# A change to a kernel

A Trainium2 kernel in Tile for eight cores. Each change is traced through the code before it is run; then its result is given, and at the end why.

## The inputs

From the reference program:

~~~python
kernel_name = 'mk_cond_seq_d2_seqx_r2_52c14e'
~~~

The reference program's inputs, by name, type and shape, before any split over the cores:

~~~text
x: bfloat16 [8, 512, 512]
cond_1024: bfloat16 [8, 512]
L0_cond_g1: bfloat16 [512]
L0_cond_w_ada1: bfloat16 [1024, 512]
L0_cond_b_ada1: bfloat16 [1024]
L0_cond_w_qkv: bfloat16 [1536, 512]
L0_cond_b_qkv: bfloat16 [1536]
L0_cond_w_proj: bfloat16 [512, 512]
L0_cond_b_proj: bfloat16 [512]
L0_cond_g2: bfloat16 [512]
L0_cond_w_ada2: bfloat16 [1024, 512]
L0_cond_b_ada2: bfloat16 [1024]
L0_cond_w_fc1: bfloat16 [2048, 512]
L0_cond_b_fc1: bfloat16 [2048]
L0_cond_w_fc2: bfloat16 [512, 2048]
L0_cond_b_fc2: bfloat16 [512]
L1_cond_norm1_w: bfloat16 [512]
L1_cond_film1_w: bfloat16 [512, 1024]
L1_cond_film1_b: bfloat16 [1024]
L1_cond_q_w: bfloat16 [512, 512]
L1_cond_q_b: bfloat16 [512]
L1_cond_k_w: bfloat16 [512, 512]
L1_cond_k_b: bfloat16 [512]
L1_cond_v_w: bfloat16 [512, 512]
L1_cond_v_b: bfloat16 [512]
L1_cond_proj_w: bfloat16 [512, 512]
L1_cond_proj_b: bfloat16 [512]
L1_cond_norm2_w: bfloat16 [512]
L1_cond_film2_w: bfloat16 [512, 1024]
L1_cond_film2_b: bfloat16 [1024]
L1_cond_mlp_w1: bfloat16 [512, 2048]
L1_cond_mlp_b1: bfloat16 [2048]
L1_cond_mlp_w2: bfloat16 [2048, 512]
L1_cond_mlp_b2: bfloat16 [512]
~~~

## The kernel

This version passes the check below. Parts that the changes do not touch are left out, as marked.

~~~python
from contextlib import ExitStack
from concourse import mybir
import concourse.bass as bass
AF = mybir.ActivationFunctionType
ALU = mybir.AluOpType
AX = mybir.AxisListType
BF = mybir.dt.bfloat16
F16 = mybir.dt.float16
F32 = mybir.dt.float32
I16 = mybir.dt.int16
ALL8 = ("core_a", "core_b", "hbm")
AB = ("core_a", "core_b")
GROUPS = [list(range(8))]
# ... lines 14 to 34 left out
def kernel(tc, ins, outs):
    nc = tc.nc
    out = outs[0]
    V, S, G, T = nc.vector, nc.scalar, nc.gpsimd, nc.tensor
    ET = mybir.EngineType
    L0 = lambda n: ins["L0_cond_" + n]
    L1 = lambda n: ins["L1_cond_" + n]
    with ExitStack() as es:
        es.enter_context(tc.manual_schedule())
        cp = es.enter_context(tc.sbuf_pool(name="cp", bufs=1))
        wp = es.enter_context(tc.sbuf_pool(name="wp", bufs=1))
        rp = es.enter_context(tc.sbuf_pool(name="rp", bufs=1))
# ... lines 47 to 52 stand in the diff
            return gp.tile([128, n], dt, name="g", tag="g")
        def load(eng, pool, shape, nm, ap):
            t = pool.tile(shape, BF, name=nm)
            eng.dma_start(out=t[:], in_=ap)
            return t
        wa1 = load(nc.sync, st, [128, 512], "wa1", L0("w_ada1")[:, :])
        cc_ = load(nc.scalar, cp, [8, 512], "cond", ins["cond_1024"][:, :])
        wqkv = load(nc.sync, st, [128, 768], "wqkv", L0("w_qkv")[:, :].rearrange("(p j) i -> p (j i)", j=6))
        ba1 = load(nc.scalar, cp, [8, 128], "ba1", L0("b_ada1")[:].partition_broadcast(8))
# ... lines 62 to 68 stand in the diff
            tc.add_manual_dep(dma.ins, inst.ins.name,
                              mybir.DependencyInfo(mybir.DependencyClass.Sync, mybir.DependencyReason.DATA),
                              reason="keep bulk loads behind a small exchange")
        idb = cp.tile([128, 128], BF, name="idb")
        idf = cp.tile([128, 128], F32, name="idf")
        idh = cp.tile([128, 128], F16, name="idh")
        onf = cp.tile([128, 128], F32, name="onf")
        onb = cp.tile([1, 128], BF, name="onb")
        G.memset(idf[:], 0.0)
        G.affine_select(out=idf[:], in_=idf[:], pattern=[[-1, 128]], compare_op=ALU.not_equal, fill=1.0, base=0,
# ... lines 79 to 82 left out
        V.tensor_copy(idh[:], idf[:])
        cnt = cp.tile([1, 6], F32, name="cnt")
        for i, n in enumerate((1024 * 512, 1536 * 512, 1024 * 512, 512 * 512, 2048 * 512, 2048 * 512)):
# ... lines 86 to 90 left out
        p1536 = cp.tile([128, 1], F32, name="p1536")
        V.memset(p1536[:], 1536.0)
# ... lines 93 to 101 left out
        def rstd_of(ss, n):
            ms = sp.tile([128, 4], F32, name="ms", tag="ms")
            G.tensor_scalar(out=ms[:, :n], in0=ss, scalar1=1e-6, scalar2=None, op0=ALU.add)
            rs = sp.tile([128, 4], F32, name="rstd", tag="rstd")
            G.tensor_tensor(out=rs[:, :n], in0=ms[:, :n], in1=mhalf[:, :n], op=ALU.pow)
            return rs
        def quant(xm, dst):
            m = sp.tile([128, 4], F32, name="qm", tag="qm")
            V.tensor_reduce(out=m[:, 0:1], in_=xm, axis=AX.X, op=ALU.max, apply_absolute_value=True)
            V.tensor_scalar(out=m[:, 1:2], in0=m[:, 0:1], scalar1=1e-5, scalar2=1.0 / 127, op0=ALU.max, op1=ALU.mult)
            V.reciprocal(m[:, 2:3], m[:, 1:2])
            y = wk_.tile([128, 512], F16, name="qy", tag="qy", bufs=3)
            V.tensor_scalar(out=y[:], in0=xm, scalar1=m[:, 2:3], scalar2=1536.0, op0=ALU.mult, op1=ALU.add)
            V.tensor_scalar(out=dst, in0=y[:], scalar1=1536.0, scalar2=m[:, 1:2], op0=ALU.subtract, op1=ALU.mult)
        def transpose4(src, dst, eng, pool=None):
            ps = (pool or gps)(BF)
            for k in range(4):
                T.transpose(ps[:, 128 * k:128 * k + 128], src[:, 128 * k:128 * k + 128], idb[:])
            v = ps[:].rearrange("p (k c) -> p k c", c=128)
            if eng is S:
                S.activation(dst, v, AF.Copy)
            else:
                V.tensor_copy(dst, v)
        def modq_a(xnt, A, B, E=V):
            xm = wk_.tile([128, 512], BF, name="xm", tag="xm", bufs=4)
# ... lines 127 to 144 stand in the diff
            V.tensor_tensor(out=xm[:], in0=xm[:], in1=B[:], op=ALU.add)
            xq = wk_.tile([128, 512], BF, name="xq", tag="xq", bufs=3)
            quant(xm[:], xq[:])
            transpose4(xq[:], dst, eng, pool)
        x1a = cp.tile([1, 8, 2], F32, name="x1a")
        x1b = cp.tile([1, 8, 4], F32, name="x1b")
        e1r = st.tile([1, 8, 128], BF, name="e1r")
        e2r = cp.tile([1, 8, 640], BF, name="e2r")
        w1_ = wp.tile([128, 8192], BF, name="w1", tag="w1")
        qkvT = w1_[:, 0:6144].rearrange("p (r f) -> p r f", r=8)
        projT = w1_[:, 6144:8192].rearrange("p (r f) -> p r f", r=8)
        fc1T = wp.tile([128, 8, 1024], BF, name="fc1T", tag="w2")
# ... lines 157 to 169 stand in the diff
                cc.wait_inc(cc.sems[i], inc, acquire=[acq])
            junk = st.tile([128, 1024], BF, name="junk")
            acc = st.tile([128, 2], F32, name="acc")
            accb = st.tile([128, 4], F32, name="accb")
            def sums(a, c0, n, dst, i):
                ps = sps()
                T.matmul(ps[0:1, 0:n], onf[:, 0:1], a[:, 0:n], start=True, stop=True)
                x = st.tile([1, 4], F32, name="x1s%d" % i)
                r = V.tensor_tensor(out=x[:, 0:n], in0=ps[0:1, 0:n], in1=cnt[:, c0:c0 + n], op=ALU.mult)
                share(dst[:], x[:, 0:n], i, dst[:])
                return r
            V.tensor_reduce(out=acc[:, 0:1], in_=wa1[:], axis=AX.X, op=ALU.add, apply_absolute_value=True)
            S.activation(junk[:, 0:768], wqkv[:], AF.Abs, accum_out=acc[:, 1:2])
            cm = st.tile([8, 4], F32, name="cm")
            V.tensor_reduce(out=cm[:, 0:1], in_=cc_[:], axis=AX.X, op=ALU.max, apply_absolute_value=True)
            V.tensor_scalar(out=cm[:, 1:2], in0=cm[:, 0:1], scalar1=1e-5, scalar2=1.0 / 127, op0=ALU.max, op1=ALU.mult)
            V.reciprocal(cm[:, 2:3], cm[:, 1:2])
            sent_a = sums(acc, 0, 2, x1a, 0)
            xt = rp.tile([128, 4, 512], BF, name="xt")
            for t in range(0, 4, 2):
                d = nc.sync.dma_start(out=xt[:, t:t + 2],
                                      in_=ins["x"][0].rearrange("(p t) f -> p t f", t=4)[:, t:t + 2])
                if t == 0:
                    after(d, sent_a)
            wq = load(nc.sync, st, [128, 512], "wq", L1("q_w")[:, :])
# ... lines 195 to 208 stand in the diff
                T.transpose(ps[:, 32 + 8 * k:40 + 8 * k], cc_[:, 128 * k:128 * k + 128], idb[0:8, 0:8])
            S.activation(junk[:], wf1[:], AF.Abs, accum_out=accb[:, 2:3])
            V.tensor_reduce(out=accb[:, 0:1], in_=wa2[:], axis=AX.X, op=ALU.add, apply_absolute_value=True)
            V.tensor_copy(cT[:].rearrange("p a k b -> p (a k b)"), ps[:, 0:64])
            V.tensor_reduce(out=accb[:, 1:2], in_=wpr[:], axis=AX.X, op=ALU.add, apply_absolute_value=True)
            V.tensor_reduce(out=accb[:, 3:4], in_=wf2[:], axis=AX.X, op=ALU.add, apply_absolute_value=True)
            sums(accb, 2, 4, x1b, 1)
            def scales(xr, n, nm):
                ps = sps()
                T.matmul(ps[:, 0:8 * n], onf[0:1, :], xr[:].rearrange("p r f -> p (r f)"), start=True, stop=True)
                isw = cp.tile([128, n], F32, name="isw" + nm)
                sw = cp.tile([128, n], F32, name="sw" + nm)
                V.tensor_reduce(out=isw[:], in_=ps[:, 0:8 * n].rearrange("p (r f) -> p f r", r=8), axis=AX.X,
                                op=ALU.add)
# ... lines 223 to 235 stand in the diff
            def tpevac(ps, nb, dst, eng):
                v = ps[:, 0:128 * nb].rearrange("p (j c) -> p j c", c=128)
                if eng is V:
                    V.tensor_scalar(out=dst, in0=v, scalar1=1536.0, scalar2=None, op0=ALU.subtract)
                else:
                    S.activation(dst, v, AF.Identity, bias=m1536[:, 0:1])
            ssx = st.tile([128, 4], F32, name="ssx")
            for t in range(4):
                S.activation(junk[:, 0:512], xt[:, t], AF.Square, scale=512 ** -0.5, accum_out=ssx[:, t:t + 1])
            iswa, swa = scales(x1a, 2, "a")
            a1T = st.tile([128, 4, 128], BF, name="a1T")
            pa = tpost(tern(wa1, swa[:, 0:1], 512, "a1"), 4)
            yq = tern(wqkv, swa[:, 1:2], 768, "qkv")
            tpevac(pa, 4, a1T[:], V)
            ps = sps()
            for k in range(4):
                T.matmul(ps[0:8, 0:128], cT[:, 0, k], a1T[:, k], start=(k == 0), stop=(k == 3))
            e1 = st.tile([8, 128], BF, name="e1")
            sent_e1 = V.scalar_tensor_tensor(out=e1[:], in0=ps[0:8, 0:128], scalar=iswa[0:8, 0:1], in1=ba1[:],
                                             op0=ALU.mult, op1=ALU.add)
            share(e1r[:], e1[:], 2, e1r[:], rearrange="R (S p) f -> S p R f")
            qkvS = st.tile([128, 768], BF, name="qkvS")
            tpevac(tpost(yq, 6), 6, qkvS[:].rearrange("p (c j) -> p j c", j=6), V)
            rx = rstd_of(ssx[:], 4)
            share(qkvT, qkvS[:], 3, w1_[:, 0:6144])
# ... lines 261 to 263 left out
            for nm, src, n in (
                ("bqk", L0("b_qkv")[0:1024], 8), ("bf1", L0("b_fc1")[:], 16), ("mb1", L1("mlp_b1")[:], 16),
                ("n1", L1("norm1_w")[:], 4), ("n2", L1("norm2_w")[:], 4), ("qb", L1("q_b")[:], 4),
                ("vb", L1("v_b")[:], 4),
            ):
                d = nc.sync.dma_start(out=stg[r0:r0 + n, :], in_=src.rearrange("(r c) -> r c", c=128))
                if r0 == 0:
                    after(d, sent_e1)
                rows[nm] = r0
# ... lines 273 to 306 stand in the diff
                a = cp.tile([128, 512], BF, name="modA" + nm)
                V.scalar_tensor_tensor(out=a[:], in0=ps[:], scalar=1.0, in1=gb[:], op0=ALU.add, op1=ALU.mult)
                ps = pool()
                T.matmul(ps[:], onb[0:1, :], er[:, 4:8, 0:128], start=True, stop=True)
                b = cp.tile([128, 512], BF, name="modB" + nm)
                if eng is S:
                    S.activation(b[:], ps[:], AF.Copy)
# ... lines 314 to 338 stand in the diff
            kT = rp.tile([128, 4, 512], BF, name="kT", tag="d")
            vv = rp.tile([128, 4, 512], BF, name="vv", tag="e")
            isa = lambda i: iswa[:, i:i + 1]
            isb = lambda i: iswb[:, i:i + 1]
            def proj_q(g, hf):
                tk = slice(256 * hf, 256 * hf + 256)
                ps = gps(n=256)
                for k in range(4):
                    T.matmul(ps[:], WQ[:, k, 128 * g:128 * g + 128], xdT[:, k, tk], start=(k == 0), stop=(k == 3))
                V.tensor_scalar(out=qT[:, g, tk], in0=ps[:], scalar1=isa(1), scalar2=col("bqk", g), op0=ALU.mult,
                                op1=ALU.add)
            def proj_k(g):
                ps = gps()
                for k in range(4):
                    T.matmul(ps[:], WQ[:, k, 512 + 128 * g:640 + 128 * g], xdT[:, k], start=(k == 0), stop=(k == 3))
                    if k == 1:
# ... lines 355 to 417 stand in the diff
            yield
            fcol = []
            for i, nm in ((0, "n1"), (1, "n2")):
                ps = gps()
                for r in range(8):
                    T.matmul(ps[:, r:r + 1], e2r[:, r, 128 + 128 * i:256 + 128 * i], onb[0:1, 0:1], start=True,
                             stop=True)
                f = cp.tile([128, 8], F32, name="fcol%d" % i)
                V.scalar_tensor_tensor(out=f[:, 0:4], in0=ps[:, 0:4], scalar=1.0, in1=vec[:, rows[nm]:rows[nm] + 4],
                                       op0=ALU.add, op1=ALU.mult)
                V.tensor_copy(f[:, 4:8], ps[:, 4:8])
                fcol.append(f)
                yield
            ps = gps()
            T.matmul(ps[:], onb[0:1, :], e2r[:, 0:2, 384:640], start=True, stop=True)
            bvp = cp.tile([128, 512], BF, name="bvp")
            V.tensor_copy(bvp[:], ps[:])
            ucol = cp.tile([128, 4], F32, name="ucol")
            V.tensor_copy(ucol[:].rearrange("p (h t) -> p h t", h=2), aw[:, 0:2, 256:258])
            late.update(A2=A2, B2=B2, fcol=fcol, bvp=bvp, ucol=ucol)
        late = {}
        res = es.enter_context(tc.sbuf_pool(name="res", bufs=10, reuse_waits="tile"))
        oT = [rp.tile([128, 4, 256], BF, name="oT%d" % i, tag="f%d" % i) for i in range(2)]
        zs = [cp.tile([128, 256], BF, name="zs%d" % i) for i in range(2)]
        odT = rp.tile([128, 4, 512], BF, name="odT", tag="a")
        x1, x2, x3 = [None] * 4, [None] * 4, [None] * 4
        xdT2 = rp.tile([128, 4, 512], BF, name="xdT2", tag="b")
        SC0 = 32 ** -0.5
        def sumsq(x):
            j = wk_.tile([128, 512], BF, name="sqj", tag="qj")
            ss = sp.tile([128, 1], F32, name="ss", tag="ss")
            S.activation(j[:], x[:], AF.Square, scale=512 ** -0.5, accum_out=ss[:])
            return rstd_of(ss[:], 1)
        def attn_out(t, pool):
            hf, tk = t // 2, slice(128 * (t % 2), 128 * (t % 2) + 128)
            pz = pool(BF)
            T.transpose(pz[:, 0:128], zs[hf][:, tk], idb[:])
# ... lines 455 to 458 left out
            G.tensor_tensor(out=xb[:], in0=xt[:, t], in1=bpb[:], op=ALU.add)
            rz = sp.tile([128, 4, 4], F32, name="rz", tag="rz")
            zv = pz[:, 0:128].rearrange("p (h r) -> p r h", h=4)
            V.reciprocal(rz[:, :, 0:2], zv[:, 0:4, 2:4])
            V.reciprocal(rz[:, :, 2:4], zv[:, 0:4, 0:2])
            ot = wk_.tile([128, 512], BF, name="ot", tag="ot")
            V.tensor_tensor(out=ot[:].rearrange("p (a d) -> p a d", d=32), in0=ps[:].rearrange("p (a d) -> p a d", d=32),
                            in1=rz[:].rearrange("p g h -> p (g h)").unsqueeze(2).to_broadcast([128, 16, 32]),
                            op=ALU.mult)
            V.tensor_tensor(out=ot[:], in0=ot[:], in1=bvb[:], op=ALU.add)
            oq = wk_.tile([128, 512], BF, name="oq", tag="oq")
            quant(ot[:], oq[:])
            yield
            transpose4(oq[:], odT[:, :, 128 * t:128 * t + 128], V, pool)
            yield
# ... lines 474 to 477 left out
            V.scalar_tensor_tensor(out=x1[t][:], in0=ps[:], scalar=isb(1), in1=xb[:], op0=ALU.mult, op1=ALU.add)
            yield
            rs = sumsq(x1[t])
            yield
            xn1 = wk_.tile([128, 512], BF, name="xn1", tag="xn1")
            V.tensor_scalar(out=xn1[:], in0=x1[t][:], scalar1=rs[:, 0:1], scalar2=None, op0=ALU.mult)
            G.tensor_tensor(out=x1[t][:], in0=x1[t][:], in1=bf2b[:], op=ALU.add)
            xm = modq_a(xn1[:], late["A2"], late["B2"])
            xq = wk_.tile([128, 512], BF, name="xq", tag="xq", bufs=3)
# ... lines 487 to 495 stand in the diff
        P = {}
        def scores(e):
            hf, g, kp, pr = units[e]
            sc = ap_.tile([128, 2, 2, 256], F32, name="sc", tag="sc")
            for kt in range(2):
                for j in range(2):
                    h = 32 * (2 * pr + j)
                    k0 = 128 * (2 * kp + kt)
                    T.matmul(sc[:, j, kt], kT[h:h + 32, g, k0:k0 + 128], qT[h:h + 32, g, 256 * hf:256 * hf + 256],
                             start=True, stop=True)
            P[e] = pp.tile([128, 2, 2, 256], BF, name="pt", tag="pt")
            S.activation(P[e][:], sc[:], AF.Exp, scale=SC0)
        pacc = {}
        def av(e):
            hf, g, kp, pr = units[e]
            if kp == 0 and pr == 0:
                pacc["o"] = op_.tile([128, 256], F32, name="po", tag="po")
                if g == 0:
                    pacc["z"] = op_.tile([128, 256], F32, name="pz", tag="pz")
            po, pz = pacc["o"], pacc["z"]
            for k2 in range(2):
                kt = 2 * kp + k2
                for j in range(2):
                    h = 2 * pr + j
                    T.matmul(po[32 * h:32 * h + 32, :], vv[:, kt, 128 * g + 32 * h:128 * g + 32 * h + 32], P[e][:, j, k2],
                             start=(kt == 0), stop=(kt == 3))
                for j in range(2):
                    z = 32 * ((2 * pr + j + 2) % 4)
                    T.matmul(pz[z:z + 32, :], selz[:, g], P[e][:, j, k2], start=(kt == 0 and g == 0),
                             stop=(kt == 3 and g == 3))
            if (kp, pr) == (1, 1):
                V.tensor_copy(oT[hf][:, g], po[:])
                if g == 3:
                    V.tensor_copy(zs[hf][:], pz[:])
        nrm = cp.tile([16, 4], F32, name="nrm")
        def norms(src, n, i, c):
# ... lines 532 to 534 left out
            V.tensor_reduce(out=nrm[:, i:i + 1], in_=ps[:, 0:n], axis=AX.X, op=ALU.max)
        sqs = {}
        def square(src, g, c):
            if (src, g) not in sqs:
                sqs[src, g] = pp.tile([128, 512], BF, name="sq", tag="sq", bufs=8)
            G.tensor_tensor(out=sqs[src, g][:, c], in0=(qT, kT)[src][:, g, c], in1=(qT, kT)[src][:, g, c], op=ALU.mult)
        def guard_flag(hf):
            c = slice(256 * hf, 256 * hf + 256)
            norms(0, 256, 0, c)
            yield
            if hf == 0:
                norms(1, 512, 1, slice(0, 512))
                yield
            V.tensor_tensor(out=nrm[:, 2:3], in0=nrm[:, 0:1], in1=nrm[:, 1:2], op=ALU.mult)
            ps = gp.tile([1, 16], F32, name="g", tag="g")
            T.transpose(ps[:], nrm[:, 2:3], idf[0:16, 0:16])
            V.tensor_reduce(out=nrm[0:1, 3:4], in_=ps[:], axis=AX.X, op=ALU.max)
            flag = cp.tile([1, 1], mybir.dt.int32, name="flag%d" % hf)
            V.tensor_scalar(out=flag[:], in0=nrm[0:1, 3:4], scalar1=64.0 * 64.0 * 32.0, scalar2=None, op0=ALU.is_gt)
            late["flag", hf] = flag
        def true_max(hf):
# ... lines 556 to 558 left out
            with tc.If(fl > 0, preferred_fallthrough_block=False):
                V.memset(zs[hf][:], 1.0)
                with tc.For_i(0, 4) as g, tc.For_i(0, 2) as t:
                    qg = fb.tile([128, 128], BF, name="qg", tag="qg")
                    V.tensor_copy(qg[:], flat(qT)[:, bass.ds(g * 512 + t * 128 + 256 * hf, 128)])
                    kg = fb.tile([128, 512], BF, name="kg", tag="kg")
                    V.tensor_copy(kg[:], flat(kT)[:, bass.ds(g * 512, 512)])
                    vg = fb.tile([128, 4, 128], BF, name="vg", tag="vg")
                    V.tensor_copy(vg[:], vv[:, :, bass.ds(g * 128, 128)])
                    og = fb.tile([128, 128], BF, name="og", tag="og")
                    for h in range(4):
                        hp = slice(32 * h, 32 * h + 32)
                        ps = gps()
                        T.matmul(ps[:], qg[hp, :], kg[hp, :], start=True, stop=True)
                        m = fb.tile([128, 4], F32, name="fm", tag="fm")
                        V.tensor_reduce(out=m[:, 0:1], in_=ps[:], axis=AX.X, op=ALU.max)
                        V.tensor_scalar(out=m[:, 1:2], in0=m[:, 0:1], scalar1=-SC0, scalar2=None, op0=ALU.mult)
                        p = fb.tile([128, 512], BF, name="fp", tag="fp")
                        S.activation(p[:], ps[:], AF.Exp, bias=m[:, 1:2], scale=SC0, accum_out=m[:, 2:3])
                        V.reciprocal(m[:, 3:4], m[:, 2:3])
                        V.tensor_scalar(out=p[:], in0=p[:], scalar1=m[:, 3:4], scalar2=None, op0=ALU.mult)
                        pT = fb.tile([128, 4, 128], BF, name="fpT", tag="fpT")
                        transpose4(p[:], pT[:], V)
                        po = gps(n=128)
                        for kt in range(4):
                            T.matmul(po[hp, :], vg[:, kt, 32 * h:32 * h + 32], pT[:, kt], start=(kt == 0),
                                     stop=(kt == 3))
                        V.tensor_copy(og[hp, :], po[hp, :])
                    V.tensor_copy(flat(oT[hf])[:, bass.ds(g * 256 + t * 128, 128)], og[:])
        def seq(*fs):
            for f in fs:
                r = f()
                if r is not None:
                    yield from r
# ... lines 593 to 607 stand in the diff
                26: [o1], 27: [o0], 28: [o1], 29: [o0, o1]}
        n = len(units)
        for e in range(n):
            hf, g, kp, pr = units[e]
            if e == 14:
                proj_q(0, 1)
                square(0, 0, qb)
            if e + 1 < n:
# ... lines 616 to 626 stand in the diff
            if e == 26:
                gB = guard_flag(1)
                next(gB)
            if e == 28:
                next(gB, None)
        av(n - 1)
        for f in (fillB, o0, o1):
            for _ in f:
                pass
        true_max(1)
        att.close()
        A2, B2, fcol, bvp, ucol = (late[k] for k in ("A2", "B2", "fcol", "bvp", "ucol"))
        g6 = es.enter_context(tc.psum_pool(name="g6", bufs=6, reuse_waits="tile"))
        hp_ = es.enter_context(tc.sbuf_pool(name="hp", bufs=1, reuse_waits="tile"))
# ... lines 641 to 647 left out
        def fc(hf, W, src, bias, scale, absmax):
            tk = slice(256 * hf, 256 * hf + 256)
            hT[hf] = hp_.tile([128, 16, 256], BF, name="hT", tag="hT%d" % hf)
            if absmax:
                tr = trs[hf] = hp_.tile([128, 4, 256], BF, name="tr", tag="tr", bufs=2)
            for j in range(16):
# ... lines 654 to 656 left out
                if scale is None:
                    S.activation(hT[hf][:, j], ps[:], AF.Gelu, bias=col(bias, j))
                else:
                    S.activation(hT[hf][:, j], ps[:], AF.Gelu, bias=col(bias, j), scale=scale)
                if absmax and j % 4 == 3:
                    ab = tr
                    if j > 3:
                        ab = hp_.tile([128, 4, 256], BF, name="ab", tag="ab", bufs=2)
# ... lines 665 to 724 left out
        def l1_tt(hf):
            tk = slice(256 * hf, 256 * hf + 256)
            for g in range(4):
# ... lines 728 to 731 left out
                S.activation(TT[:, g, tk], ps[:], AF.Identity, bias=ucol[:, g:g + 1])
        def l1_vp(t):
# ... lines 734 to 737 left out
            S.activation(vp[:, t], ps[:], AF.Copy)
            G.tensor_tensor(out=x2[t][:], in0=x2[t][:], in1=bvp[:], op=ALU.add)
        def l1_attn(t):
# ... lines 741 to 743 left out
            sc = 512 ** -0.5
            m = sp.tile([128, 4], F32, name="am", tag="am")
            V.tensor_reduce(out=m[:, 0:1], in_=ps[:], axis=AX.X, op=ALU.max)
            V.tensor_scalar(out=m[:, 1:2], in0=m[:, 0:1], scalar1=-sc, scalar2=None, op0=ALU.mult)
            p = wk_.tile([128, 512], BF, name="p1", tag="p1")
            S.activation(p[:], ps[:], AF.Exp, bias=m[:, 1:2], scale=sc, accum_out=m[:, 2:3])
            yield
            V.reciprocal(m[:, 3:4], m[:, 2:3])
            pT = wk_.tile([128, 4, 128], BF, name="pT", tag="pT")
            transpose4(p[:], pT[:], V)
            yield
            po = gps6()
            for kt in range(4):
                T.matmul(po[:], pT[:, kt], vp[:, kt], start=(kt == 0), stop=(kt == 3))
            x3[t] = res.tile([128, 512], F32, name="res", tag="res")
            V.scalar_tensor_tensor(out=x3[t][:], in0=po[:], scalar=m[:, 3:4], in1=x2[t][:], op0=ALU.mult, op1=ALU.add)
        def mlp1_out(t):
            hf, i = t // 2, t % 2
            ps = gps6()
            for j in range(16):
                T.matmul(ps[:], hT[hf][:, j, 128 * i:128 * i + 128], m2[:, j], start=(j == 0), stop=(j == 15))
                if j % 4 == 3:
# ... lines 766 to 779 stand in the diff
                for g, at in others:
                    for a in at:
                        if a == i:
                            next(g, None)
                i += 1
            for g, at in others:
                for a in at:
                    if a >= i:
                        next(g, None)
        o2, o3 = attn_out(2, gps6), attn_out(3, gps6)
        next(o2)
        next(o3)
        go(fc(0, F1, xdT2, "bf1", isb(2), True), (o2, (5, 7, 8, 10, 15)), (o3, (7, 9, 10, 13, 16)))
        for f in (o2, o3):
            for _ in f:
                pass
        for h in range(2):
            nc.sync.dma_start(out=m1[:, :, 1024 * h:1024 * h + 1024],
                              in_=L1("mlp_w1")[:, 1024 * h:1024 * h + 1024].rearrange("(k p) f -> p k f", p=128))
        hA, hB = hquant(0), hquant(1)
        go(fc(1, F1, xdT2, "bf1", isb(2), True), (hA, (0, 2, 3, 4, 5, 6, 7)))
        for _ in hA:
            pass
        for h in range(2):
            nc.sync.dma_start(out=m2[:, 8 * h:8 * h + 8],
                              in_=L1("mlp_w2")[1024 * h:1024 * h + 1024, :].rearrange("(k p) f -> p k f", p=128))
        go(fc2(0), (hB, (0, 1, 2, 2, 3, 3, 3)))
        for _ in hB:
            pass
        fm = [filmed(x2[0], 0, hT1, fcol[0])]
        go(fc2(1), (fm[0], (0, 2)))
        fm.append(filmed(x2[1], 1, hT1, fcol[0]))
        go(fc2(2), (fm[0], (0,)), (fm[1], (0, 2)))
        fm.append(filmed(x2[2], 2, hT1, fcol[0]))
        go(fc2(3), (fm[1], (0,)), (fm[2], (0, 2)))
        fm.append(filmed(x2[3], 3, hT1, fcol[0]))
        next(fm[3])
        for _ in fm[0], fm[1]:
            for _ in _:
                pass
        l1_tt(0)
        for _ in fm[2]:
# ... lines 822 to 824 left out
        for _ in fm[3]:
# ... lines 826 to 858 left out
        for _ in mlp1_out(0):
            pass
        for _ in mlp1_out(1):
            pass
        for _ in fc(1, m1, hT2, "mb1", None, False):
            pass
        for _ in mlp1_out(2):
            pass
        for _ in mlp1_out(3):
            pass
~~~

## The check

Each version is built for the chip and then run in the instruction-level simulator with its race detector on. The run must end, and the outputs must be finite and agree with the reference within bounds. A version can fail by a data race, a semaphore race, a deadlock, NaN or inf, wrong values, a read of memory that it has not written, or a refusal by the build. The simulator fills memory that was never written with NaN and refuses most reads of bytes that still belong to an earlier tile. Tile gives a tile its slot at its first write; tiles of one tag take their slots in the order in which the code first writes them, while other ready work may be reordered; a deadlock over slots is found when the kernel is built. The race detector takes semaphore waits and drains, with what follows from them, as order. Queue order serves between TensorE's matmuls and transposes, except in the row-tile case below; on another engine it does not order a compute instruction's write after an earlier compute instruction's read, whatever the distance. It also counts as data races, when nothing orders them, two engines on one PSUM bank and 32-partition quadrant, reads included; two matmuls from different row tiles of one tiling mode into one bank and quadrant; and two Pool instructions in which different Q7 cores both read or both write the same 16 partitions, the cores being counted from each operand's start partition. A wait on an engine's compute instruction covers its earlier compute instructions. Most reads of SBUF or PSUM bytes last written under another tensor's name are refused, padding included.

## Change 1, to the kernel above

~~~diff
--- before.py
+++ after.py
@@ -47,6 +47,10 @@
         sp = es.enter_context(tc.sbuf_pool(name="sp", bufs=8))
         wk_ = es.enter_context(tc.sbuf_pool(name="wk", bufs=2))
         gp = es.enter_context(tc.psum_pool(name="gp", bufs=2))
+        att = ExitStack()
+        ap_ = att.enter_context(tc.psum_pool(name="ap", bufs=2))
+        op_ = att.enter_context(tc.psum_pool(name="op", bufs=1))
+        s2 = es.enter_context(tc.sbuf_pool(name="s2", bufs=1))
         ss_ = ExitStack()
         st = ss_.enter_context(tc.sbuf_pool(name="st", bufs=1))
         def gps(dt=F32, n=512):
@@ -62,7 +66,7 @@
         wa2 = load(nc.sync, st, [128, 512], "wa2", L0("w_ada2")[:, :])
         wpr = load(nc.sync, st, [128, 256], "wpr", L0("w_proj")[:, :].rearrange("(p j) i -> p (j i)", j=2))
         wf1 = load(nc.sync, st, [128, 1024], "wf1", L0("w_fc1")[:, :].rearrange("(p j) i -> p (j i)", j=8))
-        wf2 = load(nc.sync, st, [128, 1024], "wf2", L0("w_fc2")[:, :].rearrange("(p j) i -> p (j i)", j=4))
+        wf2 = load(nc.sync, s2, [128, 1024], "wf2", L0("w_fc2")[:, :].rearrange("(p j) i -> p (j i)", j=4))
         def brow(nm, ap):
             return load(nc.sync, cp, [128, 512], nm, ap.partition_broadcast(128))
         def after(dma, inst):
@@ -127,18 +131,6 @@
             E.tensor_tensor(out=xm[:], in0=xnt, in1=A[:], op=ALU.mult)
             E.tensor_tensor(out=xm[:], in0=xm[:], in1=B[:], op=ALU.add)
             return xm
-        def modq_b(xm):
-            m = sp.tile([128, 4], F32, name="qm", tag="qm")
-            V.tensor_reduce(out=m[:, 0:1], in_=xm[:], axis=AX.X, op=ALU.max, apply_absolute_value=True)
-            V.tensor_scalar(out=m[:, 1:2], in0=m[:, 0:1], scalar1=1e-5, scalar2=1.0 / 127, op0=ALU.max, op1=ALU.mult)
-            V.reciprocal(m[:, 2:3], m[:, 1:2])
-            y = wk_.tile([128, 512], F16, name="qy", tag="qy", bufs=3)
-            S.activation(y[:], xm[:], AF.Identity, scale=m[:, 2:3], bias=p1536[:, 0:1])
-            return y, m
-        def modq_c(y, m):
-            xq = wk_.tile([128, 512], BF, name="xq", tag="xq", bufs=3)
-            V.tensor_scalar(out=xq[:], in0=y[:], scalar1=1536.0, scalar2=m[:, 1:2], op0=ALU.subtract, op1=ALU.mult)
-            return xq
         def modq(xnt, A, B, dst, eng, pool=None):
             xm = wk_.tile([128, 512], BF, name="xm", tag="xm", bufs=4)
             V.tensor_tensor(out=xm[:], in0=xnt, in1=A[:], op=ALU.mult)
@@ -157,13 +149,18 @@
         fc2T = wp.tile([128, 8, 1024], BF, name="fc2T", tag="w3")
         aw = wp.tile([128, 8, 520], BF, name="aw")
         xdT = rp.tile([128, 4, 512], BF, name="xdT", tag="b")
-        with ss_, tc.psum_pool(name="stp", bufs=6) as stp, tc.collective(
+        turn = [0]
+        def sps(dt=F32, n=512):
+            turn[0] += 1
+            pool, tag = ((ap_, "sc"), (op_, "po"), (ap_, "sc"), (op_, "pz"))[turn[0] % 4]
+            return pool.tile([128, n], dt, name="sps", tag=tag)
+        cstack = ExitStack()
+        cc = cstack.enter_context(tc.collective(
             replica_groups=GROUPS,
             shared_outs=[x1a[:], x1b[:], e1r[:], e2r[:], w1_[:], fc1T[:], fc2T[:], aw[:]],
             sems=9,
-        ) as cc:
-            def sps(dt=F32, n=512):
-                return stp.tile([128, n], dt, name="sps", tag="sps")
+        ))
+        with ss_:
             def share(dst, src, i, acq, **kw):
                 kw = kw or dict(repeat="R p f -> S p R f")
                 inc = cc.remote_dma_broadcast_einops(dst, src, remote_sem=cc.sems[i], **kw)
@@ -195,14 +192,14 @@
             wv = load(nc.sync, st, [128, 512], "wv", L1("v_w")[:, :])
             g1b = brow("g1b", L0("g1")[:])
             wk = load(nc.sync, st, [128, 2, 512], "wk", L1("k_w")[:, :].rearrange("(t p) d -> p t d", p=128))
-            wpj = load(nc.sync, st, [128, 4, 256], "wpj", L1("proj_w")[:, :].rearrange("(k p) o -> p k o", p=128))
-            fl1 = load(nc.sync, st, [128, 4, 128], "fl1", L1("film1_w")[:, :].rearrange("(k p) o -> p k o", p=128))
-            fl2 = load(nc.sync, st, [128, 4, 128], "fl2", L1("film2_w")[:, :].rearrange("(k p) o -> p k o", p=128))
+            wpj = load(nc.sync, s2, [128, 4, 256], "wpj", L1("proj_w")[:, :].rearrange("(k p) o -> p k o", p=128))
+            fl1 = load(nc.sync, s2, [128, 4, 128], "fl1", L1("film1_w")[:, :].rearrange("(k p) o -> p k o", p=128))
+            fl2 = load(nc.sync, s2, [128, 4, 128], "fl2", L1("film2_w")[:, :].rearrange("(k p) o -> p k o", p=128))
             cqh = st.tile([8, 512], F16, name="cqh")
             cq = st.tile([8, 512], BF, name="cq")
             V.tensor_scalar(out=cqh[:], in0=cc_[:], scalar1=cm[:, 2:3], scalar2=1536.0, op0=ALU.mult, op1=ALU.add)
             V.tensor_scalar(out=cq[:], in0=cqh[:], scalar1=1536.0, scalar2=cm[:, 1:2], op0=ALU.subtract, op1=ALU.mult)
-            cT = st.tile([128, 2, 4, 8], BF, name="cT")
+            cT = s2.tile([128, 2, 4, 8], BF, name="cT")
             ps = sps(BF)
             for k in range(4):
                 T.transpose(ps[:, 8 * k:8 * k + 8], cq[:, 128 * k:128 * k + 128], idb[0:8, 0:8])
@@ -223,13 +220,13 @@
                 V.tensor_scalar(out=isw[:], in0=isw[:], scalar1=1e-5, scalar2=None, op0=ALU.max)
                 V.reciprocal(sw[:], isw[:])
                 return isw, sw
-            def tern(w, sc, n, nm):
-                y = st.tile([128, n], F16, name="y" + nm)
+            def tern(w, sc, n, nm, pool=st):
+                y = pool.tile([128, n], F16, name="y" + nm)
                 V.tensor_scalar(out=y[:], in0=w[:], scalar1=sc, scalar2=1536.0, op0=ALU.mult, op1=ALU.add)
                 V.tensor_scalar(out=y[:], in0=y[:], scalar1=1537.0, scalar2=1535.0, op0=ALU.min, op1=ALU.max)
                 return y
             def tpost(y, nb):
-                ps = stp.tile([128, 1024], F16, name="sps", tag="sps")
+                ps = sps(F16, 1024)
                 for j in range(nb):
                     T.transpose(ps[:, 128 * j:128 * j + 128], y[:, 128 * j:128 * j + 128], idh[:])
                 return ps
@@ -273,34 +270,28 @@
                 r0 += n
             bb = {}
             for nm, ap in (("ba2", L0("b_ada2")), ("fb1", L1("film1_b")), ("fb2", L1("film2_b"))):
-                bb[nm] = load(nc.sync, st, [8, 128], nm, ap[:].partition_broadcast(8))
-            pbh = load(nc.sync, st, [8, 256], "pbh", L1("proj_b")[:].partition_broadcast(8))
+                bb[nm] = load(nc.sync, s2, [8, 128], nm, ap[:].partition_broadcast(8))
+            pbh = load(nc.sync, s2, [8, 256], "pbh", L1("proj_b")[:].partition_broadcast(8))
             g2b = brow("g2b", L0("g2")[:])
             bvb = brow("bvb", L0("b_qkv")[1024:1536])
             bpb = brow("bpb", L0("b_proj")[:])
             bf2b = brow("bf2b", L0("b_fc2")[:])
             mb2b = brow("mb2b", L1("mlp_b2")[:])
             def tpb(srcs, nm):
-                ps = stp.tile([128, 1024], BF, name="sps", tag="sps")
+                ps = sps(BF, 1024)
                 for j, s in enumerate(srcs):
                     T.transpose(ps[:, 128 * j:128 * j + 128], s, idb[:])
-                r = st.tile([128, 128 * len(srcs)], BF, name=nm)
+                r = s2.tile([128, 128 * len(srcs)], BF, name=nm)
                 S.activation(r[:], ps[:, 0:128 * len(srcs)], AF.Copy)
                 return r
             blk = lambda w, k: w[:, 128 * k:128 * k + 128]
             wqT = tpb([blk(wq, k) for k in range(4)], "wqT")
             wvT = tpb([blk(wv, k) for k in range(4)], "wvT")
-            xn = rp.tile([128, 4, 512], BF, name="xn", tag="a")
-            for t in range(4):
-                S.activation(xn[:, t], xt[:, t], AF.Copy, scale=rx[:, t:t + 1])
             iswb, swb = scales(x1b, 4, "b")
             projS = st.tile([128, 256], BF, name="projS")
             ypr = tern(wpr, swb[:, 1:2], 256, "pr")
+            ppr = tpost(ypr, 2)
             ya2 = tern(wa2, swb[:, 0:1], 512, "a2")
-            yf1 = tern(wf1, swb[:, 2:3], 1024, "f1")
-            ppr = tpost(ypr, 2)
-            tpevac(ppr, 2, projS[:].rearrange("p (c j) -> p j c", j=2), S)
-            share(projT, projS[:], 4, w1_[:, 6144:8192])
             def modrows(er, gb, nm, pool, eng):
                 ps = pool()
                 T.matmul(ps[:], onb[0:1, :], er[:, 0:4, 0:128], start=True, stop=True)
@@ -314,25 +305,59 @@
                 else:
                     V.tensor_copy(b[:], ps[:])
                 return a, b
-            def fin(t, xq):
-                transpose4(xq[:], xdT[:, :, 128 * t:128 * t + 128], S)
-            A1, B1 = modrows(e1r, g1b, "1", sps, S)
+            xn = rp.tile([128, 4, 512], BF, name="xn", tag="a")
+            for t in range(2):
+                S.activation(xn[:, t], xt[:, t], AF.Copy, scale=rx[:, t:t + 1])
+            A1, B1 = modrows(e1r, g1b, "1", gps, S)
+            for t in (3, 2):
+                S.activation(xn[:, t], xt[:, t], AF.Copy, scale=rx[:, t:t + 1])
+            tpevac(ppr, 2, projS[:].rearrange("p (c j) -> p j c", j=2), S)
+            share(projT, projS[:], 4, w1_[:, 6144:8192])
             pa2 = tpost(ya2, 4)
-            a2T = st.tile([128, 4, 128], BF, name="a2T")
+            a2T = s2.tile([128, 4, 128], BF, name="a2T")
             tpevac(pa2, 4, a2T[:], S)
             wkT = tpb([wk[:, t, 128 * k:128 * k + 128] for k in range(4) for t in range(2)], "wkT")
-            pf1 = tpost(yf1, 8)
-            xm3 = modq_a(xn[:, 3], A1, B1, G)
-            xm = [modq_a(xn[:, t], A1, B1) for t in range(2)]
-            ym = [modq_b(xm[0])]
-            ym.append(modq_b(xm[1]))
-            xm.append(modq_a(xn[:, 2], A1, B1))
-            fin(0, modq_c(*ym[0]))
-            ym.append(modq_b(xm[2]))
-            fin(1, modq_c(*ym[1]))
-            ym.append(modq_b(xm3))
-            fin(2, modq_c(*ym[2]))
-            fin(3, modq_c(*ym[3]))
+            xm = [wk_.tile([128, 512], BF, name="xm", tag="xm", bufs=4) for _ in range(4)]
+            mq = [sp.tile([128, 3, 2], F32, name="mq", tag="mq") for _ in range(2)]
+            ym = [None] * 4
+            def mul_a(t, E=V):
+                E.tensor_tensor(out=xm[t][:], in0=xn[:, t], in1=A1[:], op=ALU.mult)
+            def add_b(t, E=V):
+                E.tensor_tensor(out=xm[t][:], in0=xm[t][:], in1=B1[:], op=ALU.add)
+            def amax(t):
+                V.tensor_reduce(out=mq[t // 2][:, 0, t % 2:t % 2 + 1], in_=xm[t][:], axis=AX.X, op=ALU.max,
+                                apply_absolute_value=True)
+            def step(p):
+                V.tensor_scalar(out=mq[p][:, 1], in0=mq[p][:, 0], scalar1=1e-5, scalar2=1.0 / 127, op0=ALU.max,
+                                op1=ALU.mult)
+            def inv(p):
+                V.reciprocal(mq[p][:, 2], mq[p][:, 1])
+                for t in (2 * p, 2 * p + 1):
+                    ym[t] = wk_.tile([128, 512], F16, name="qy", tag="qy", bufs=3)
+                    S.activation(ym[t][:], xm[t][:], AF.Identity, scale=mq[p][:, 2, t % 2:t % 2 + 1], bias=p1536[:, 0:1])
+            def fin(t):
+                xq = wk_.tile([128, 512], BF, name="xq", tag="xq", bufs=3)
+                V.tensor_scalar(out=xq[:], in0=ym[t][:], scalar1=1536.0, scalar2=mq[t // 2][:, 1, t % 2:t % 2 + 1],
+                                op0=ALU.subtract, op1=ALU.mult)
+                transpose4(xq[:], xdT[:, :, 128 * t:128 * t + 128], S)
+            mul_a(3, G)
+            add_b(3, G)
+            mul_a(0)
+            mul_a(1)
+            add_b(0)
+            add_b(1)
+            amax(0)
+            amax(1)
+            step(0)
+            mul_a(2)
+            inv(0)
+            add_b(2)
+            amax(2)
+            amax(3)
+            fin(0)
+            step(1)
+            fin(1)
+            inv(1)
             WQ = qkvT.rearrange("p (k h) c -> p k (h c)", h=2)
             WP = projT.rearrange("p (k h) c -> p k (h c)", h=2)
             qT = rp.tile([128, 4, 512], BF, name="qT", tag="c")
@@ -355,63 +380,83 @@
                         yield
                 V.tensor_scalar(out=kT[:, g], in0=ps[:], scalar1=isa(1), scalar2=col("bqk", 4 + g), op0=ALU.mult,
                                 op1=ALU.add)
-            def proj_v(t):
-                ps = sps()
+            def proj_v(t, ps):
                 for k in range(4):
                     T.matmul(ps[:], xdT[:, k, 128 * t:128 * t + 128], WQ[:, k, 1024:1536], start=(k == 0),
                              stop=(k == 3))
-                return ps
-            ps = sps(BF)
+            def evac_v(t, ps):
+                V.tensor_scalar(out=vv[:, t], in0=ps[:], scalar1=isa(1), scalar2=None, op0=ALU.mult)
+            ps = gps(BF)
             T.transpose(ps[:, 0:56], stg[:], idb[0:56, 0:56])
             vec = cp.tile([128, 56], F32, name="vec")
             V.tensor_copy(vec[:], ps[:, 0:56])
             vqb = cp.tile([128, 8], BF, name="vqb")
             V.tensor_copy(vqb[:], ps[:, 48:56])
             col = lambda nm, i: vec[:, rows[nm] + i:rows[nm] + i + 1]
+            vps = [op_.tile([128, 512], F32, name="vps", tag=tg) for tg in ("po", "pz")]
+            proj_v(0, vps[0])
+            fin(2)
+            proj_v(1, vps[1])
+            fin(3)
             proj_q(0, 0)
+            evac_v(0, vps[0])
             for _ in proj_k(0):
                 pass
+            yf1 = tern(wf1, swb[:, 2:3], 1024, "f1")
+            evac_v(1, vps[1])
             fc1S = st.tile([128, 1024], BF, name="fc1S")
-            tpevac(pf1, 8, fc1S[:].rearrange("p (c j) -> p j c", j=8), S)
+            tpevac(tpost(yf1, 8), 8, fc1S[:].rearrange("p (c j) -> p j c", j=8), S)
             share(fc1T[:], fc1S[:], 6, fc1T[:])
-            for t in range(4):
-                ps = proj_v(t)
-                V.tensor_scalar(out=vv[:, t], in0=ps[:], scalar1=isa(1), scalar2=None, op0=ALU.mult)
-            e2 = st.tile([8, 640], BF, name="e2")
-            ps = sps()
+            for t, tg in ((2, "po"), (3, "pz")):
+                ps = op_.tile([128, 512], F32, name="vps", tag=tg)
+                proj_v(t, ps)
+                evac_v(t, ps)
+        def exchange2():
+            e2 = s2.tile([8, 640], BF, name="e2")
+            ps = gps()
             for k in range(4):
                 T.matmul(ps[0:8, 0:128], cT[:, 0, k], a2T[:, k], start=(k == 0), stop=(k == 3))
             V.scalar_tensor_tensor(out=e2[:, 0:128], in0=ps[0:8, 0:128], scalar=iswb[0:8, 0:1], in1=bb["ba2"][:],
                                    op0=ALU.mult, op1=ALU.add)
-            for i, (fw, fb) in enumerate(((fl1, "fb1"), (fl2, "fb2"))):
-                ps = sps()
+            ps = gps()
+            for i, (fw, fb_) in enumerate(((fl1, "fb1"), (fl2, "fb2"))):
                 for k in range(4):
-                    T.matmul(ps[0:8, 0:128], cT[:, 1, k], fw[:, k], start=(k == 0), stop=(k == 3))
-                V.tensor_tensor(out=e2[:, 128 + 128 * i:256 + 128 * i], in0=ps[0:8, 0:128], in1=bb[fb][:], op=ALU.add)
-            vrep = st.tile([128, 4, 8], BF, name="vrep")
+                    T.matmul(ps[0:8, 128 * i:128 * i + 128], cT[:, 1, k], fw[:, k], start=(k == 0), stop=(k == 3))
+                V.tensor_tensor(out=e2[:, 128 + 128 * i:256 + 128 * i], in0=ps[0:8, 128 * i:128 * i + 128],
+                                in1=bb[fb_][:], op=ALU.add)
+            vrep = s2.tile([128, 4, 8], BF, name="vrep")
             V.tensor_copy(vrep[:], vqb[:, 4:8].unsqueeze(2).to_broadcast([128, 4, 8]))
-            ps = sps()
+            yield
+            ps = gps()
             for k in range(4):
                 T.matmul(ps[0:8, 0:256], vrep[:, k], wpj[:, k], start=(k == 0), stop=(k == 3))
             V.tensor_tensor(out=e2[:, 384:640], in0=ps[0:8, 0:256], in1=pbh[:], op=ALU.add)
             share(e2r[:], e2[:], 5, e2r[:], rearrange="R (S p) f -> S p R f")
-            fc2S = st.tile([128, 2, 512], BF, name="fc2S")
-            tpevac(tpost(tern(wf2, swb[:, 3:4], 1024, "f2"), 8), 8, fc2S[:].rearrange("p k (c j) -> p j k c", j=4), S)
+        def share_fc2():
+            yf2 = tern(wf2, swb[:, 3:4], 1024, "f2", s2)
+            yield
+            fc2S = s2.tile([128, 2, 512], BF, name="fc2S")
+            ps = gps(F16, 1024)
+            for j in range(8):
+                T.transpose(ps[:, 128 * j:128 * j + 128], yf2[:, 128 * j:128 * j + 128], idh[:])
+            tpevac(ps, 8, fc2S[:].rearrange("p k (c j) -> p j k c", j=4), V)
             share(fc2T[:], fc2S[:].rearrange("p k f -> p (k f)"), 7, fc2T[:])
-            aws = st.tile([128, 520], BF, name="aws")
+        def share_aw():
+            aws = s2.tile([128, 520], BF, name="aws")
             G.memset(aws[:, 258:264], 0.0)
-            ps = sps()
+            ps = gps()
             for k in range(4):
                 T.matmul(ps[:, 0:256], blk(wqT, k), wkT[:, 256 * k:256 * k + 256], start=(k == 0), stop=(k == 3))
             for t in range(2):
                 for k in range(4):
                     T.matmul(ps[:, 256 + t:257 + t], wkT[:, 256 * k + 128 * t:256 * k + 128 * t + 128], vqb[:, k:k + 1],
                              start=(k == 0), stop=(k == 3))
-            S.activation(aws[:, 0:258], ps[:, 0:258], AF.Copy)
-            ps = sps()
+            V.tensor_copy(aws[:, 0:258], ps[:, 0:258])
+            yield
+            ps = gps()
             for k in range(4):
                 T.matmul(ps[:, 0:256], blk(wvT, k), wpj[:, k], start=(k == 0), stop=(k == 3))
-            S.activation(aws[:, 264:520], ps[:, 0:256], AF.Copy)
+            V.tensor_copy(aws[:, 264:520], ps[:, 0:256])
             share(aw[:], aws[:], 8, aw[:])
         def second_rows():
             A2, B2 = modrows(e2r, g2b, "2", gps, V)
@@ -487,9 +532,6 @@
             quant(xm[:], xq[:])
             yield
             transpose4(xq[:], xdT2[:, :, 128 * t:128 * t + 128], V, pool)
-        att = ExitStack()
-        ap_ = att.enter_context(tc.psum_pool(name="ap", bufs=2, reuse_waits="tile"))
-        op_ = att.enter_context(tc.psum_pool(name="op", bufs=1, reuse_waits="tile"))
         pp = att.enter_context(tc.sbuf_pool(name="pp", bufs=4, reuse_waits="tile"))
         fb = att.enter_context(tc.sbuf_pool(name="fb", bufs=1, reuse_waits="tile"))
         units = [(hf, g, kp, pr) for hf in range(2) for g in range(4) for kp in range(2) for pr in range(2)]
@@ -593,15 +635,17 @@
                 yield
         scores(0)
         qa, qb = slice(0, 256), slice(256, 512)
-        fill = {}
-        fillA = seq(*sum(([lambda g=g: proj_k(g), lambda g=g: (proj_q(g, 0), square(0, g, qa), square(1, g, qb),
-                                                                square(1, g, qa))[0]]
-                          for g in range(1, 4)), []),
-                    second_rows, lambda: guard_flag(0))
+        rows2 = second_rows()
+        def kq(g):
+            yield from proj_k(g)
+            yield
+            proj_q(g, 0)
+            square(0, g, qa)
+            square(1, g, slice(0, 512))
+        fillA = seq(lambda: kq(1), lambda: exchange2(), lambda: kq(2), share_fc2, lambda: kq(3), share_aw,
+                    lambda: guard_flag(0))
         square(0, 0, qa)
         square(1, 0, slice(0, 512))
-        for g in range(1, 4):
-            pass
         fillB = seq(*[lambda g=g: (proj_q(g, 1), square(0, g, qb))[0] for g in range(1, 4)])
         o0, o1 = attn_out(0, gps), attn_out(1, gps)
         plan = {16: [o0, o1], 17: [fillB], 18: [fillB], 20: [o0], 21: [o0], 22: [o1, o0], 23: [o1, fillB], 24: [o1], 25: [o0],
@@ -616,11 +660,15 @@
                 scores(e + 1)
             if e < 16:
                 next(fillA, None)
+            if e in (13, 14, 15):
+                next(rows2, None)
             if e > 0:
                 av(e - 1)
             if e == 16:
-                for _ in fillA:
-                    pass
+                for f in (fillA, rows2):
+                    for _ in f:
+                        pass
+                cstack.close()
                 true_max(0)
             for f in plan.get(e, ()):
                 next(f, None)
@@ -766,14 +814,15 @@
                     yield
             ot = wk_.tile([128, 512], BF, name="fo", tag="fo")
             V.tensor_tensor(out=ot[:], in0=ps[:], in1=x3[t][:], op=ALU.add)
-            ga = hp_.tile([128, 8, 512], BF, name="ga", tag="ga", bufs=2)
-            with tc.collective(replica_groups=GROUPS, shared_outs=[ga[:]], sems=1) as c2:
-                inc = c2.remote_dma_broadcast_einops(ga[:], ot[:], remote_sem=c2.sems[0],
+            ga = gab[:, t % 2]
+            with tc.collective(replica_groups=GROUPS, shared_outs=[ga], sems=1) as c2:
+                inc = c2.remote_dma_broadcast_einops(ga, ot[:], remote_sem=c2.sems[0],
                                                      repeat="R p f -> S p R f")
-                c2.wait_inc(c2.sems[0], inc, acquire=[ga[:]])
-            nc.sync.dma_start(out=out.rearrange("b (p t) f -> p b t f", t=4)[:, :, t], in_=ga[:])
+                c2.wait_inc(c2.sems[0], inc, acquire=[ga])
+            nc.sync.dma_start(out=out.rearrange("b (p t) f -> p b t f", t=4)[:, :, t], in_=ga)
         m1 = wp.tile([128, 4, 2048], BF, name="m1", tag="w1")
         m2 = wp.tile([128, 16, 512], BF, name="m2", tag="w2")
+        gab = wp.tile([128, 2, 8, 512], BF, name="gab", tag="w3")
         def go(main, *others):
             i = 0
             for _ in main:
~~~

### Trace

1. Hunks in order.
   - Pools: `ap_` and `op_` (PSUM) move ahead of `st`, without `reuse_waits`. A new SBUF pool `s2` is added. `wf2` goes to `s2`.
   - `modq_b` and `modq_c` are removed.
   - `sps` now rotates over tags `po`, `sc`, `pz`, `sc`. The nine-semaphore collective moves to `cstack`.
   - `wpj`, `fl1`, `fl2`, `cT`, `bb`, `pbh`, `a2T`, the `tpb` results and others move to `s2`. `tern` gains a `pool` argument, and `tpost` uses `sps`.
   - The first modulation becomes `mul_a`, `add_b`, `amax`, `step`, `inv`, `fin`, with `mq` of [128,3,2].
   - V projections use tags `po` and `pz`. Exchange 2, the fc2 share and the aw share become generators outside `ss_`.
   - `fillA` is rebuilt with `kq`, `rows2` is driven at e = 13, 14, 15, and `cstack.close()` is at e = 16.
   - The output gathers use `gab`, in `wp` tag `w3`.

2. PSUM space. `gp` has 2 banks. `sc` is 2*2*256*4 = 4096 bytes, so 2 banks times 2 buffers is 4. `po` and `pz` are one bank each. The sum is 8 banks of 2 KiB, exactly the size that the Trainium skill's PSUM page gives. `sps(F16, 1024)` and `sps(BF, 1024)` are 2048 bytes, one bank. After `att.close()`, `g6` takes the 6 freed banks. This fits.

3. Does a single-buffer tag get held across the next tile of the same tag? `turn` gives 1 to `po`, 2 to `sc`, 3 to `pz`, 4 to `sc`. `ppr = tpost(ypr, 2)` is live across `modrows(e1r, g1b, "1", gps, S)`, but that call uses `gps`, so no `sps` tile intervenes before `tpevac(ppr, ...)`. `vps[0]` and `vps[1]` sit in `po` and `pz`; both `evac_v` calls come before the `tpost(yf1, 8)` tile and before the t = 2, 3 tiles. No cycle shows here.

4. Do the late generators read `st` tiles after `ss_` has closed? `exchange2` reads `cT`, `a2T`, `fl1`, `fl2`, `bb`, `wpj`, `pbh`, all in `s2`, and `vqb` in `cp`. `share_fc2` reads `wf2` in `s2` and passes `s2` to `tern`. `share_aw` reads `wqT`, `wvT`, `wkT`, `wpj`, in `s2`. None is in `st`. The collective is still open until e = 16, and every share has been issued by then.

5. First modulation. `amax(0)`, `amax(1)` write columns 0 and 1 of `mq[0][:, 0]`, `step(0)` writes row 1, and `inv(0)` writes row 2 and `ym[0]`, `ym[1]`. `qy` has 3 buffers: `inv(1)` asks for two more after `fin(0)` and `fin(1)`. `amax(3)` follows `add_b(3, G)`. All parts of `mq` are written before they are read. The all-G ops are elementwise in SBUF, which GpSimd may access.

6. The attention schedule. Who writes `qT` and `kT` for group g, and when? `units` nests hf, g, kp, pr with 4 units per g, so unit 4 starts g = 1, unit 8 starts g = 2, unit 12 starts g = 3. `scores(e)` reads `qT[h:h + 32, g, 256 * hf:256 * hf + 256]` and `kT[h:h + 32, g, ...]`. In the loop, `scores(e + 1)` is printed before `if e < 16: next(fillA, None)`. So `scores(8)` runs in trip 7, after the `next` calls of trips 0 to 6 only.

7. Count the yields. `proj_k` yields once, at k == 1. `kq` adds one bare `yield` after `yield from proj_k(g)`, then does `proj_q(g, 0)` and the squares. `seq` yields after each entry, since its `yield` stands at the indentation of `r = f()`. `exchange2` and `share_fc2` have one yield each of their own.
   - trip 0: `proj_k(1)`, k = 0, 1.
   - trip 1: rest of `proj_k(1)`, writing `kT[:, 1]`.
   - trip 2: `proj_q(1, 0)`.
   - trip 3: first part of `exchange2`.
   - trip 4: its rest.
   - trip 5: first half of `proj_k(2)`.
   - trip 6: its rest, writing `kT[:, 2]`.
   - trip 7: `proj_q(2, 0)`, writing `qT[:, 2, 0:256]`.
   - trips 8, 9: `share_fc2`.
   - trip 10: first half of `proj_k(3)`.
   - trip 11: rest, writing `kT[:, 3]`.
   - trip 12: `proj_q(3, 0)`.

8. Test against the readers. `scores(4)` in trip 3 follows the writes of trips 1 and 2: good. `scores(8)` in trip 7 comes before that trip's `next(fillA)`, so `qT[:, 2, 0:256]` has no writer yet. Is there another one? `proj_q(0, 0)` writes group 0 only, `fillB` holds `proj_q(g, 1)`, which is the other half and starts at e = 17. Nothing else printed writes it. `scores(12)` in trip 11 similarly precedes the trip 11 write of `kT[:, 3]` and the trip 12 write of `qT[:, 3, 0:256]`.

9. Could reordering save it? Dependencies follow the traced accesses: a write traced after a read is held behind that read, so `proj_q(2, 0)` cannot supply it. The old list put `proj_q(2, 0)` in trip 5 and `proj_q(3, 0)` in trip 8, ahead of trips 7 and 11, which confirms the count. Two trips were inserted for `exchange2`, one for each bare `yield`, and two for `share_fc2`; the one-trip margin is gone.

10. Remaining places. `rows2` at e = 13 reads `e2r`, shared in trip 4. `gab` is 2*8*512*2 = 16384 bytes, the size of `fc2T` in the same tag `w3`. The lines with the last use of fc2T are left out, but tag order follows program order. No earlier fault shows.

11. Forecast: on every schedule, the TensorE matmuls of `scores(8)` take as moving operand bytes of `qT` that nobody has written. The bytes are NaN-filled in the simulator. The read of unwritten memory comes first.

Verdict before the run: it reads memory that it has not written, or goes out of bounds (chance of passing: 4 in 100).

### Result

The version read memory that it had not written, or went out of bounds.

~~~text
concourse.bass_interp.WorkerFailure: Worker process crashed during simulation: 1 (exit code 1), 2 (exit code 1), 3 (exit code 1), 4 (exit code 1), 5 (exit code 1), 6 (exit code 1), 7 (exit code 1), 8 (exit code 1)
Worker 1 raised RuntimeError: Attempt to read data for sbuf tensor qT_447 (id: 95) accessed memory that's uninitialized
(The other workers' errors are in this exception's `raised`, and on stderr.)
~~~

## Trying a fix

Steps 7 and 8 found it: the message's qT_447 is `qT`, whose group 2 `scores(8)` reads in trip 7 before `proj_q(2, 0)`. The same slip at `scores(12)` concerns `kT` and `qT` of group 3. Groups 2 and 3 must be complete by trips 6 and 10.

~~~diff
--- before.py
+++ after.py
@@ -643,5 +643,5 @@
             square(0, g, qa)
             square(1, g, slice(0, 512))
-        fillA = seq(lambda: kq(1), lambda: exchange2(), lambda: kq(2), share_fc2, lambda: kq(3), share_aw,
+        fillA = seq(lambda: kq(1), lambda: kq(2), lambda: exchange2(), lambda: kq(3), share_fc2, share_aw,
                     lambda: guard_flag(0))
         square(0, 0, qa)
~~~

`kq(2)` now takes trips 3 to 5, `exchange2` 6 and 7, `kq(3)` 8 to 10, `share_fc2` 11 and 12, and `share_aw` 13 and 14. Thus `scores(8)` and `scores(12)` follow their writers, and `rows2` still follows both shares that it reads. No tile is added and the shares keep their order. The risk is a later fault, such as a race around the early collective or `gab`, that the crash hid. Chance of passing: 68 in 100.

The patched version passed the check.

The run confirms the new order of the fill list; it was not run on a chip. The patch cures both late groups and keeps every part of the change, but the send of `e2r` moves from trip 4 to trip 7, and group 3 is complete in trip 10, with no trip to spare. The forecast's "`rows2` still follows both shares that it reads" is false as worded: it starts in trip 13, before the share of `aw` in trip 14. Each of its reads still follows its own share: those of `e2r` come after the send in trip 7, and that of `aw`, drained at e = 16, after trip 14.

## Why change 1 failed

The rule comes from the code and the check: a read traced ahead of its only writer finds unwritten bytes, and no reordering supplies them. In the passing kernel nothing stood between the groups in the fill list, so group 2 was complete one trip before its limit and group 3 two. A chip would be harmed (not run): those matmuls would take whatever SBUF held, and the attention of group 2 would be wrong.

The trace in hindsight. The forecast was right. Steps 6 to 8 decided it, by fixing the place of the scores and counting the yields.

Step 9 is false where it says "Two trips were inserted for `exchange2`, one for each bare `yield`": `exchange2` holds one bare `yield`, and the second trip comes from the `yield` in `seq`. Its total of two stands. "The one-trip margin" is right for group 2 alone; group 3 had two trips, with `proj_q(3, 0)` in trip 8 and `scores(12)` in trip 11.

Step 10 names `e2r` as what `rows2` reads and passes over `aw`, which its last part reads for `ucol`. That step also says that the last use of `fc2T` is left out; this failure left that place untested, while the patched version, which keeps `gab`, ran clean in the simulator.

To carry over. When work is added to a generator that is advanced once per trip, recount every yield, the driver's own included, and compare the trip of each write with the trip of its first read, noting which is issued first within a trip.
